# A change to a kernel

A Trainium2 kernel in raw Bass. Each change is traced through the code before it is run; then its result is given, and at the end why.

## The inputs

The reference program's inputs, by name, type and shape:

~~~text
x: float32 [32, 128, 128]
ctx_768: float32 [32, 120, 96]
g_xattn: float32 [2]
g_ffn: float32 [2]
L0_xattn_Wq: float32 [128, 128]
L0_xattn_bq: float32 [128]
L0_xattn_Wk: float32 [96, 128]
L0_xattn_bk: float32 [128]
L0_xattn_Wv: float32 [96, 128]
L0_xattn_bv: float32 [128]
L0_xattn_Wo: float32 [128, 128]
L0_xattn_bo: float32 [128]
L0_ffn_gate_w: float32 [64, 128]
L0_ffn_gate_bias: float32 [64]
L0_ffn_eg_w: float32 [64, 64, 128]
L0_ffn_eu_w: float32 [64, 64, 128]
L0_ffn_ed_w: float32 [64, 128, 64]
L0_ffn_sg_w: float32 [128, 128]
L0_ffn_su_w: float32 [128, 128]
L0_ffn_sd_w: float32 [128, 128]
L1_xattn_Wq: float32 [128, 1024]
L1_xattn_Wk: float32 [96, 1024]
L1_xattn_Wv: float32 [96, 1024]
L1_xattn_Wo: float32 [1024, 128]
L1_xattn_bo: float32 [128]
L1_ffn_g1: float32 [128]
L1_ffn_g2: float32 [128]
L1_ffn_w_down: float32 [128, 64]
L1_ffn_wq: float32 [64, 64]
L1_ffn_wk: float32 [64, 64]
L1_ffn_wv: float32 [64, 64]
L1_ffn_w_up: float32 [64, 128]
L1_ffn_router_w: float32 [128, 8]
L1_ffn_w1: float32 [8, 128, 256]
L1_ffn_w2: float32 [8, 256, 128]
L1_ffn_w3: float32 [8, 128, 256]
~~~

## The kernel

This version passes the check below. Parts that the changes do not touch are left out, as marked.

~~~python
from contextlib import ExitStack, contextmanager
import numpy as np
import concourse.bass as bass
from concourse import mybir
F32 = mybir.dt.float32
F32R = mybir.dt.float32r
F16 = mybir.dt.float16
BF16 = mybir.dt.bfloat16
I32 = mybir.dt.int32
ALU = mybir.AluOpType
ACT = mybir.ActivationFunctionType
AX = mybir.AxisListType
P = 128
NB = 32
NQ = NB // 4
D = 128
# ... lines 17 to 19 left out
HG = 4
NG = H // HG
# ... lines 22 to 25 left out
E0, I0 = 64, 64
E1, I1 = 8, 256
LAT = 64
def wait(eng, sem, count):
    if isinstance(count, int) and count <= 0:
        return
    eng.wait_ge(sem, count)
# ... lines 33 to 40 left out
def keep_low(eng, low, x, high):
    return eng.tensor_tensor(low.bitcast(F32R), x, high, ALU.subtract)
def split_product(pe, out, w, x, start=True, stop=True):
    pe.matmul(out, w[0].bitcast(F32R), x[0].bitcast(F32R), start=start, stop=False)
    pe.matmul(out, w[1].bitcast(F32R), x[0].bitcast(F32R), start=False, stop=False)
    return pe.matmul(out, w[0].bitcast(F32R), x[1].bitcast(F32R), start=False, stop=stop)
def build(nc, x, ctxT, gx, gf, w, consts, out, stop_after=99):
    top = ExitStack()
    with top:
        def sb(name, shape, dt=F32, ctx=top):
            return ctx.enter_context(nc.sbuf_tensor(name, shape, dt))
        in_use = []
        def sem(name):
            in_use.append(nc.alloc_semaphore(name))
            return in_use[-1]
# ... lines 56 to 59 left out
        banks = top.enter_context(nc.psum_tensor("bank", [P, 8, 512], F32))
        bank = [banks[:, i, :] for i in range(8)]
        X = sb("X", [P, NB, D])
        XC = sb("XC", [P, NB, D])
        stat = sb("stat", [P, 4, NB])
        ident = sb("ident", [P, P])
# ... lines 66 to 72 left out
        small = {}
# ... lines 74 to 84 left out
        b_combD = nc.dram_tensor("b_comb", (E0, NB * P), F32, kind="Internal").ap()
        e_combD = nc.dram_tensor("e_comb", (E1, NB * P), F32, kind="Internal").ap()
# ... lines 87 to 100 left out
        def load(eng, dst, src, s):
            eng.dma_start(dst, src).then_inc(s, 16)
            if s is s_load:
                loads.append(1)
# ... lines 105 to 108 left out
            def sync(sp):
                for q in range(4):
                    load(sp, X[:, 8 * q:8 * q + 8, :], x[8 * q:8 * q + 8].rearrange("b t d -> t b d"), s_xload)
                load(sp, ident[:], consts["ident"], s_load)
                load(sp, headsel[:], consts["headsel"], s_load)
                load(sp, maxsel[:], consts["maxsel"], s_load)
                load(sp, rope[:], consts["rope"], s_load)
                load(sp, causal[:], consts["causal"], s_load)
                load(sp, causalT[:], consts["causalT"], s_load)
                load(sp, wkT[:], w["c_wkT"].rearrange("(h p) e -> p h e", p=C_DH), s_load)
                load(sp, wqT[:], w["c_wqT"].rearrange("(h p) d -> p h d", p=C_DH), s_load)
                load(sp, c_wo[:], w["c_wo"].rearrange("(j p) d -> p j d", p=P), s_load)
                for t, name in ((bo1, "c_bo"), (bv0, "a_bv"), (gb0, "a_gbias")):
                    load(sp, t[:], w[name].partition_broadcast(P), s_load)
            @staticmethod
            def scalar(act):
                load(act, gates[:, 0:2], gx.partition_broadcast(P), s_load)
                load(act, gates[:, 2:4], gf.partition_broadcast(P), s_load)
                load(act, bo0[:], w["a_bo"].partition_broadcast(P), s_load)
                for name in small_names:
                    load(act, small[name][:], w[name], s_load)
                act.wait_ge(s_load, all_loads)
                act.activation(tg[:], gates[:], ACT.Tanh).then_inc(s_tg, 1)
                for g in range(NG):
                    act.wait_ge(s_mt, g + 1)
                    act.activation(mT[:, HG * g:HG * g + HG, :], bank[g][0:DC, :].rearrange("p (h d) -> p h d", h=HG),
                                   ACT.Copy, scale=C_DH ** -0.5)
# ... lines 136 to 164 left out
        def stats(tag, bias=None, second=False, src=X, setup=None):
# ... lines 166 to 237 left out
            def __init__(self, tag, ctx, banks, gain=None, lookahead=1):
                self.xn = [sb(f"{tag}_xn{i}", [P, 4, D], ctx=ctx) for i in range(2)]
                self.xs = [sb(f"{tag}_xs{i}", [P, 512], ctx=ctx) for i in range(2)]
                self.banks, self.gain = banks, gain
                self.s_scaled = sem(tag + "_scaled")
                self.s_turned = sem(tag + "_turned")
                self.s_xs = sem(tag + "_xs")
                self.s_used = sem(tag + "_xs_used")
# ... lines 246 to 264 left out
        def quads_ahead(eng, before, body, most=2):
# ... lines 266 to 279 left out
        def attend_both_ways(tag, ctx, Q, K, V, nk, wo, dst, sums=None):
# ... lines 281 to 346 left out
            with nc.Block() as block:
# ... lines 348 to 401 left out
                def _(pe):
# ... lines 403 to 407 left out
                    def score_phase(t, v, groups, bt, vt, turned):
# ... lines 409 to 412 left out
                        for qp, kp in ((0, 0), (0, 1), (1, 0)):
# ... lines 414 to 419 left out
                            if has(bt):
                                for g in turned:
                                    rows = group_rows(g)
# ... lines 423 to 426 left out
                    def shift(u, groups):
                        for g in groups:
                            rows = group_rows(g)
# ... lines 430 to 485 left out
                def _(act):
# ... lines 487 to 496 left out
                    def body(t, v):
# ... lines 498 to 502 left out
                        if has(t - 1):
                            act.wait_ge(s_mt, t)
                            wait(act, s_shB, t - 2)
                            for h in range(HG):
                                i = act.activation(mrow[1 - u][:, h, :].bitcast(F32R), side_b[:, 0:P], ACT.Copy,
                                                   scale=maxsel[:, h:h + 1])
# ... lines 509 to 524 left out
                def _(dve):
# ... lines 526 to 543 left out
                    def body(t, v):
# ... lines 545 to 565 left out
                        if has(t):
# ... lines 567 to 569 left out
                            parts = mz[u][:].rearrange("p (g c) -> p g c", g=NG)
# ... lines 571 to 604 left out
        K = [sb(f"a_K_{part}", [P, NB * P], ctx=att) for part in ("high", "low")]
        V = sb("a_V", [NKV, NB * D], ctx=att)
        own = ExitStack()
# ... lines 608 to 623 left out
        with nc.Block() as block:
# ... lines 625 to 661 left out
            def _(act):
                def body(q, u, ahead):
# ... lines 664 to 670 left out
                    act.activation(qt[u][:], q_b[u][:], ACT.Identity, scale=A_SCALE, bias=small["a_bq"][:, 0:1],
                                   accum_out=sums[:, bass.ds(NQ + q, 1)]).then_inc(s_qcopy, 1)
                quads_ahead(act, lambda: norm.copy(act, 0, 0), body, 1)
            @block.vector
            def _(dve):
# ... lines 676 to 679 left out
                def body(q, u, ahead):
                    dve.wait_ge(s_k, q + 1)
                    wait(dve, s_klow, q - 1)
                    dve.tensor_scalar(kt[u][:, :, 0:NKV], k_b[u][:, 0:4 * NKV].rearrange("p (b k) -> p b k", b=4),
                                      small["a_bk"][:, 0:1], None, ALU.add).then_inc(s_kcopy, 1)
# ... lines 685 to 692 left out
                    keep_high(dve, Q[0][:, bass.ds(q * 512, 512)], qt[u][:]).then_inc(s_qhigh, 1)
                quads_ahead(dve, before, body)
        own.close()
        own = ExitStack()
        attend_both_ways("a_att", own, Q, K, V, NKV, small["a_wo"], X, sums)
        own.close()
# ... lines 699 to 711 stand in the diff
            gu = [sb(f"{tag}_gu{i}", [P, 512], ctx=own) for i in range(2)]
            hid = [sb(f"{tag}_hid{i}", [P, 512], ctx=own) for i in range(2)]
            hid_high = [sb(f"{tag}_hid_high{i}", [P, 512], ctx=own) for i in range(4)]
            hid_low = [sb(f"{tag}_hid_low{i}", [P, 512], ctx=own) for i in range(4)]
            gate_b, up_b, down_b = bank[0:4], bank[4:6], bank[6:8]
            s_w = [sem(f"{tag}_weights{i}") for i in range(2)]
# ... lines 718 to 722 left out
            s_gu = sem(tag + "_gated")
            s_wh = sem(tag + "_weights_high")
            s_wl = sem(tag + "_weights_split")
# ... lines 726 to 744 left out
            def unit(gr, c, k, per=1):
                return gr * (32 // per) + c * (4 // per) + k // per
# ... lines 747 to 763 stand in the diff
                            for r in range(2):
                                rows = combD[bass.ds(gr * 8 + half * 4, 4), c * 512:(c + 1) * 512]
                                sp.dma_start(comb[k][64 * r:64 * r + 64],
                                             rows.rearrange("(u r) t -> r u t", r=2)[r].partition_broadcast(64))\
                                    .then_inc(s_c[k], 16)
                        else:
                            sp.dma_start(comb[k][:], combD[bass.ds(gr * 2 + half, 1), c * 512:(c + 1) * 512]
                                         .partition_broadcast(P)).then_inc(s_c[k], 16)
                    def group(gr, wb, last=False):
                        for c in range(NQ):
# ... lines 774 to 783 stand in the diff
                        with stepped(sp, 2, groups - 2, 2) as gr:
                            group(gr, 0)
                            group(gr + 1, 1)
                    group(groups - 2, 0)
# ... lines 788 to 804 stand in the diff
                        for j in range(8):
                            n = unit(gr, c, j)
                            pool.wait_ge(s_hh, n + 1)
                            wait(pool, s_d, n - 3)
                            keep_low(pool, hid_low[j % 4][:], hid[j % 2][:], hid_high[j % 4][:]).then_inc(s_h, 1)
# ... lines 810 to 813 left out
                def _(pe):
                    def down(gr, c, k, wb):
# ... lines 816 to 821 left out
                        split_product(pe, down_b[(k // 4) % 2][:], [t[:, u * D:(u + 1) * D] for t in wds[wb]],
                                      (hid_high[k % 4][:], hid_low[k % 4][:]), start=(u == 0),
                                      stop=(u == 3)).then_inc(s_d, 1)
                    def pair(gr, c, wb, before, prepare=False):
                        for j in range(8):
                            n = unit(gr, c, j)
# ... lines 828 to 834 stand in the diff
                            wait(pe, s_gu, n - 1)
                            split_product(pe, up_b[j % 2][:], [t[:, u * P:(u + 1) * P] for t in wus[wb]],
                                          x_parts).then_inc(s_u, 1)
                            if j >= 3:
                                down(gr, c, j - 3, wb)
# ... lines 840 to 845 left out
                def _(act):
                    def high_hidden(n, k):
                        act.wait_ge(s_p, n + 1)
                        wait(act, s_d, n - 3)
                        act.activation(hid_high[k % 4][:].bitcast(F32R), hid[k % 2][:], ACT.Copy).then_inc(s_hh, 1)
                    def pair(gr, c, wb, before, prepare=False):
                        for j in range(8):
                            n = unit(gr, c, j)
                            act.wait_ge(s_g, n + 1)
                            act.activation(gate_b[j % 4][:], gate_b[j % 4][:], ACT.Silu).then_inc(s_silu, 1)
# ... lines 856 to 860 left out
                def _(dve):
                    def add(gr, c, k):
# ... lines 863 to 868 left out
                        dve.tensor_tensor(y, down_b[(k // 4) % 2][:], y, ALU.add).then_inc(s_y, 1)
                    def pair(gr, c, wb, before, prepare=False):
                        for j in range(8):
                            n = unit(gr, c, j)
                            dve.wait_ge(s_u, n + 1)
                            if j % 2 == 0:
                                dve.wait_ge(s_c[j // 2], (gr * 8 + c + 2) * 8 * per)
                            wait(dve, s_p, n - 1)
                            dve.tensor_tensor(gu[j % 2][:], up_b[j % 2][:], comb[j // 2][:, (j % 2) // share, :],
                                              ALU.mult).then_inc(s_gu, 1)
                            dve.wait_ge(s_gu, n + 1)
                            dve.wait_ge(s_silu, n + 1)
                            wait(dve, s_h, n - 1)
                            dve.tensor_tensor(hid[j % 2][:], gate_b[j % 4][:], gu[j % 2][:], ALU.mult).then_inc(s_p, 1)
                            if prepare and j % 2 == 1 and j < 6:
# ... lines 884 to 891 stand in the diff
                    add(groups - 1, NQ - 2, 7)
            own.close()
        def add_experts(tag, YT, gate, store):
# ... lines 895 to 900 left out
            with nc.Block() as block:
                @block.scalar
                def _(act):
                    def body(q, u):
                        wait(act, s_t, q - 1)
                        act.activation(ys[u][:], YT[:, bass.ds(q * 512, 512)], ACT.Copy,
                                       scale=gate).then_inc(s_ys, 1)
# ... lines 908 to 918 left out
                def _(dve):
                    def body(q, u):
                        dve.wait_ge(s_t, q + 1)
                        d = X[:, bass.ds(q * 4, 4), :].rearrange("p b d -> p (b d)")
                        dve.tensor_tensor(d, bank[u][:], d, ALU.add).then_inc(s_x, 1)
                    over_quads(dve, body)
                if store:
                    @block.sync
                    def _(sp):
                        def body(q, u):
                            sp.wait_ge(s_x, q + 1)
                            sp.dma_start(out[bass.ds(q * 4, 4)].rearrange("b t d -> t b d"),
                                         X[:, bass.ds(q * 4, 4), :]).then_inc(s_st, 16)
# ... lines 932 to 935 left out
        def pad_top(pool, t, first, total, last_sem):
# ... lines 937 to 955 stand in the diff
            s_root = sem(tag + "_root_set")
            s_rs = sem(tag + "_rstd")
            s_shift = sem(tag + "_shift_ready")
            s_scaled = sem(tag + "_scaled")
# ... lines 960 to 963 left out
            s_logit = sem(tag + "_logits")
            s_cb = sem(tag + "_comb_ready")
            s_ct = sem(tag + "_comb_turned")
            s_cc = sem(tag + "_comb_copied")
            turn_b = bank[0:2]
            logits = [bank[2 + i][:, 0:4 * ne] for i in range(2)]
# ... lines 970 to 988 stand in the diff
                        for b in range(4 * q, 4 * q + 4):
                            i = dve.bn_stats(bn[:, b, :], src[:, b, :])
                        i.then_inc(s_bn, 1)
                    def gather_stats(q):
                        dve.wait_ge(s_bn, q + 1)
                        for b in range(4 * q, 4 * q + 4):
                            i = dve.bn_aggr(mv[:, b, :], bn[:, b, :])
                        i.then_inc(s_mv, 1)
                    def variance(q):
# ... lines 998 to 1004 stand in the diff
                            dve.tensor_tensor(shift[:, part], mv[:, part, 0], mv[:, part, 0], ALU.mult).then_inc(s_shift, 1)
                    def mean_square(q):
                        part = slice(4 * q, 4 * q + 4)
                        if not centred:
# ... lines 1009 to 1015 stand in the diff
                            gather_stats(t - 1)
                        if 0 <= t - 2 < NQ:
# ... lines 1018 to 1023 stand in the diff
                    pool.memset(root[:], -0.5).then_inc(s_root, 1)
                    pool_setup(pool)
                    pool.wait_ge(s_root, 1)
                    def roots(q):
# ... lines 1028 to 1036 stand in the diff
                        chunk = slice(q * 512, q * 512 + 512)
# ... lines 1038 to 1066 stand in the diff
                        act.wait_ge(s_turned, q + 1)
                        act.activation(XT[0][:, q * 512:q * 512 + 512].bitcast(F32R), turn_b[u][:], ACT.Copy,
                                       **kw).then_inc(s_xhigh, 1)
                        wait(act, s_xt, q - 1)
# ... lines 1071 to 1080 stand in the diff
                        if 0 <= t - 1 < NQ:
# ... lines 1082 to 1092 stand in the diff
                        u = q % 2
# ... lines 1094 to 1100 stand in the diff
                        pe.wait_ge(s_xs, q + 1)
                        wait(pe, s_scored, q - 1)
                        for j in range(4):
                            i = pe.matmul(logits[u][:, j * ne:(j + 1) * ne], xs[u][:, j * P:(j + 1) * P], gateT[:],
                                          start=True, stop=True)
                        i.then_inc(s_logit, 1)
                    def turn_comb(q):
                        u = q % 2
                        pe.wait_ge(s_cb, q + 1)
                        pe.wait_ge(s_xs, NQ)
                        wait(pe, s_cc, q - 1)
                        for k in range(turns):
                            i = pe.transpose(turned_comb[u][:, k * P:(k + 1) * P],
                                             comb[q][:].rearrange("p j e -> p (j e)")[:, k * P:(k + 1) * P], ident[:])
                        i.then_inc(s_ct, 1)
                    for t in range(NQ + 1):
                        if t < NQ:
# ... lines 1118 to 1130 stand in the diff
                self.eng, self.s, self.n = eng, s, start
            def carried(self, i):
# ... lines 1133 to 1136 left out
                self.n = self.n + 1
                self.eng.wait_ge(self.s, self.n)
        moe = ExitStack()
# ... lines 1140 to 1145 stand in the diff
        gs = sb("b_gs", [P, 4, G0 + 4], ctx=own)
        gr_ = sb("b_gr", [P, 4, G0 + 4], ctx=own)
        g8 = sb("b_g8", [P, 4, 8], ctx=own)
        ms = sb("b_ms", [P, 4, E0 + 2], ctx=own)
        mr = sb("b_mr", [P, 4, E0 + 2], ctx=own)
        m8 = sb("b_m8", [P, 4, 8], ctx=own)
        cw = [sb(f"b_cw{i}", [P, 4, E0], ctx=own) for i in range(NQ)]
        ssum = sb("b_ssum", [P, NQ, 4], ctx=own)
        s_sig = sem("b_sigmoid")
# ... lines 1155 to 1158 left out
        def b_scores(logits, s_logit, s_cb):
            def dve_scores(dve):
                chain = Chain(dve, s_bv, 0)
                dve.wait_ge(s_pad, 2)
                for q in range(NQ):
# ... lines 1164 to 1182 left out
                    chain(dve.scalar_tensor_tensor(cw[q][:], mr[:, :, 0:E0], -BIG, ms[:, :, 0:E0], ALU.is_equal, ALU.mult))
                    chain(dve.tensor_reduce(ssum[:, q, :], cw[q][:], AX.X, ALU.add))
                    chain(dve.tensor_scalar(ssum[:, q, :], ssum[:, q, :], 1e-8, None, ALU.add))
                    dve.reciprocal(ssum[:, q, :], ssum[:, q, :]).then_inc(s_rc, 1)
            def act_scores(act, q):
# ... lines 1188 to 1205 stand in the diff
        sh_low = [sb(f"sh_hid_low{i}", [P, 512], ctx=own) for i in range(2)]
        sh_w = [[sb(f"sh_w{i}_{part}", [P, P], ctx=own) for part in ("high", "low")] for i in range(3)]
        s_swh = sem("sh_weights_high")
        s_swl = sem("sh_weights_split")
        s_gu = sem("sh_gate_up")
        s_sil = sem("sh_gate_up_stored")
        s_shp = sem("sh_product")
        s_shh = sem("sh_hidden_high")
        s_shl = sem("sh_hidden_split")
        s_sd = sem("sh_down")
# ... lines 1216 to 1222 stand in the diff
                    for k in range(3):
                        keep_high(pool, sh_w[k][0][:], cls.weights[k][:]).then_inc(s_swh, 1)
                        pool.wait_ge(s_swh, k + 1)
                        keep_low(pool, sh_w[k][1][:], cls.weights[k][:], sh_w[k][0][:]).then_inc(s_swl, 1)
                if 0 <= t < NQ:
                    u = t % 2
                    pool.wait_ge(s_sil, t + 1)
                    pool.tensor_tensor(sh_up[u][:], sh_up[u][:], sh_gate[u][:], ALU.mult).then_inc(s_shp, 1)
                if 0 <= t - 1 < NQ:
                    u = (t - 1) % 2
                    pool.wait_ge(s_shh, t)
                    keep_low(pool, sh_low[u][:], sh_up[u][:], sh_high[u][:]).then_inc(s_shl, 1)
            @classmethod
# ... lines 1236 to 1248 stand in the diff
                    return
# ... lines 1250 to 1275 stand in the diff
        if stop_after == 2:
            return dump()
        stats("c_stat", bias=bo1)
        att = ExitStack()
        XT = [sb(f"c_XT_{part}", [P, NB * P], ctx=att) for part in ("high", "low")]
        own = ExitStack()
        norm = Norm("cn", own, bank[0:2])
        s_xhigh = sem("cn_high")
        with nc.Block() as block:
# ... lines 1285 to 1288 left out
            def _(act):
                def body(q, u):
                    act.wait_ge(norm.s_turned, q + 1)
                    act.activation(XT[0][:, bass.ds(q * 512, 512)].bitcast(F32R), bank[u][:], ACT.Copy).then_inc(s_xhigh, 1)
                over_quads(act, body)
            @block.vector
            def _(dve):
                def low(q, u):
                    dve.wait_ge(s_xhigh, q + 1)
                    chunk = bass.ds(q * 512, 512)
                    keep_low(dve, XT[1][:, chunk], bank[u][:], XT[0][:, chunk]).then_inc(norm.s_xs, 1)
# ... lines 1300 to 1309 left out
        own = ExitStack()
        def parts(name, shape, count=None):
            if count is None:
                return [sb(f"{name}_{part}", shape, ctx=own) for part in ("high", "low")]
# ... lines 1314 to 1322 left out
        shift = sb("c_shift", [P, 8, HG], ctx=own)
# ... lines 1324 to 1326 left out
        key_b, side_b, score_b, turn_b, out_b = bank[0], bank[1], bank[2:4], bank[4:6], bank[6:8]
        s_cs = [sem(f"c_ctx_loaded{i}") for i in range(2)]
        s_wh = sem("c_weights_high")
        s_wl = sem("c_weights_split")
# ... lines 1331 to 1337 left out
        s_shift = sem("c_shift_ready")
# ... lines 1339 to 1358 left out
        with nc.Block() as block:
# ... lines 1360 to 1471 left out
            def _(act):
                act.wait_ge(s_vzero, 1)
                def slot(bb, j):
# ... lines 1475 to 1488 left out
                    if here(bb, j - 1):
# ... lines 1490 to 1494 left out
                        for h in range(HG):
                            i = act.activation(prob[k][:, h, :], score_b[g % 2][:, h * NKV:(h + 1) * NKV], ACT.Exp,
                                               bias=shift[:, k, h:h + 1], accum_out=sums[:, k, h:h + 1])
# ... lines 1498 to 1556 left out
        own = ExitStack()
# ... lines 1558 to 1561 left out
        part = [sb(f"d_part{i}", [P, 4, 512], ctx=own) for i in range(2)]
        s_wh = sem("d_wrot_high_ready")
        s_wl = sem("d_wrot_split")
# ... lines 1565 to 1571 left out
        with nc.Block() as block:
# ... lines 1573 to 1587 left out
            def _(pe):
                def down(q, u):
# ... lines 1590 to 1636 left out
            def _(dve):
                def low_latents(q, u):
                    dve.wait_ge(s_lh, q + 1)
                    keep_low(dve, lat[u][LAT:P], bank[2][LAT:P, :], lat[u][LAT:P]).then_inc(s_lat, 1)
                def before():
                    keep_high(dve, wrot_high[:].rearrange("p k d -> p (k d)"), small["d_rot"][:]).then_inc(s_wh, 1)
# ... lines 1643 to 1645 left out
                def body(q, u, ahead):
                    wait(dve, s_sum, 2 * q - 2)
                    for k in range(4):
# ... lines 1649 to 1651 left out
                        dve.tensor_tensor(part[u][:, k, :].rearrange("p (b t) -> p b t", b=4),
                                          bank[4 + k][:].rearrange("p (b t) -> p b t", b=4),
                                          rope[:, k, :].unsqueeze(1).broadcast_to([P, 4, P]), ALU.mult).then_inc(s_part, 1)
# ... lines 1655 to 1658 left out
        own = ExitStack()
        attend_both_ways("dt", own, QT, KT, V, P, small["d_up8"], Z)
        own.close()
        att.close()
        moe = ExitStack()
# ... lines 1664 to 1669 stand in the diff
        mx = sb("e_max", [P, NQ, 4], ctx=own)
        pr = sb("e_probs", [P, 4, E1 + 6], ctx=own)
        pm = sb("e_matched", [P, 4, E1 + 6], ctx=own)
        p8 = sb("e_p8", [P, 4, 8], ctx=own)
        ew = [sb(f"e_w{i}", [P, 4, 32], ctx=own) for i in range(NQ)]
        es = sb("e_sum", [P, 2 * NQ, 4], ctx=own)
        s_lg = sem("e_shifted")
# ... lines 1677 to 1680 left out
        s_res = sem("e_residual")
        E_STEPS = 8
        def e_scores(logits, s_logit, s_cb):
            def dve_scores(dve):
                chain = Chain(dve, s_ev, 0)
                def shifted(q):
                    dve.wait_ge(s_logit, q + 1)
                    l = logits[q % 2].rearrange("p (j e) -> p j e", j=4)
                    dve.tensor_reduce(mx[:, q, :], l, AX.X, ALU.max).then_inc(s_mx, 1)
                    dve.wait_ge(s_mx, q + 1)
                    wait(dve, s_ex, q - 1)
                    dve.tensor_tensor(lg[q % 2][:], l, mx[:, q, :].unsqueeze(2).broadcast_to([P, 4, E1]),
                                      ALU.subtract).then_inc(s_lg, 1)
                dve.wait_ge(s_epad, 1)
                shifted(0)
                for q in range(NQ):
# ... lines 1697 to 1712 left out
                    dve.tensor_tensor(w, w, es[:, NQ + q, :].unsqueeze(2).broadcast_to([P, 4, E1]), ALU.mult).then_inc(s_cb, 1)
            def act_scores(act, q):
                act.wait_ge(s_lg, q + 1)
                wait(act, s_ev, (q - 2) * E_STEPS + 3)
# ... lines 1717 to 1736 stand in the diff
    head = (np.arange(P) % 32) // 8
    headsel = (head[:, None] == np.arange(HG)[None, :]).astype(np.float32)
# ... lines 1739 to 1780 left out
def kernel(stop_after=99, **inputs):
# ... lines 1782 to 1792 left out
    m, weights, consts = declare(main), declare(w), declare(constants())
# ... lines 1794 to 1797 left out
~~~

## The check

Each version is built for the chip and then run in the instruction-level simulator with its race detector on. The run must end, and the outputs must be finite and agree with the reference within bounds. A version can fail by a data race, a semaphore race, a deadlock, NaN or inf, wrong values, a read of memory that it has not written, or a refusal by the build. The simulator fills memory that was never written with NaN and refuses most reads of bytes that still belong to an earlier tile.

## Change 1, to the kernel above

~~~diff
--- before.py
+++ after.py
@@ -699,13 +699,35 @@
         att.close()
         if stop_after == 1:
             return dump()
-        def experts(tag, XT, combD, s_stored, wg, wu, wd, units, share, start_from_zero, YT):
+        class ExpertWeights:
+            def __init__(self, ctx, tag, gate, up, down):
+                self.sources = gate, up, down
+                self.whole = [sb(f"{tag}_w_{k}", [P, 512], ctx=ctx) for k in ("gate", "up", "down")]
+                self.parts = [[[sb(f"{tag}_{k}_{part}{i}", [P, 512], ctx=ctx) for part in ("high", "low")] for i in range(2)]
+                              for k in ("wg", "wu", "wd")]
+                self.s_first = sem(tag + "_first_weights")
+                self.s_high = sem(tag + "_first_weights_high")
+            def load(self, sp, gr, s):
+                for k in range(2):
+                    sp.dma_start(self.whole[k][:], self.sources[k][:, bass.ds(gr * 512, 512)]).then_inc(s, 16)
+                sp.dma_start(self.whole[2][:].rearrange("p (u d) -> p u d", u=4),
+                             self.sources[2][bass.ds(gr * 512, 512)].rearrange("(u p) d -> p u d", p=P)).then_inc(s, 16)
+            def sync(self, sp):
+                self.load(sp, 0, self.s_first)
+            def scalar(self, act):
+                act.wait_ge(self.s_first, 48)
+                for k in range(3):
+                    i = act.activation(self.parts[k][0][0][:].bitcast(F32R), self.whole[k][:], ACT.Copy)
+                i.then_inc(self.s_high, 1)
+            def gpsimd(self, pool):
+                pool.wait_ge(self.s_high, 1)
+                for k in range(3):
+                    keep_low(pool, self.parts[k][0][1][:], self.whole[k][:], self.parts[k][0][0][:])
+        def experts(tag, XT, combD, s_stored, weights, units, share, start_from_zero, YT):
             own = ExitStack()
             groups = units // 4
-            whole = [sb(f"{tag}_w_{k}", [P, 512], ctx=own) for k in ("gate", "up", "down")]
-            wgs = [[sb(f"{tag}_wg_{part}{i}", [P, 512], ctx=own) for part in ("high", "low")] for i in range(2)]
-            wus = [[sb(f"{tag}_wu_{part}{i}", [P, 512], ctx=own) for part in ("high", "low")] for i in range(2)]
-            wds = [[sb(f"{tag}_wd_{part}{i}", [P, 512], ctx=own) for part in ("high", "low")] for i in range(2)]
+            whole = weights.whole
+            wgs, wus, wds = weights.parts
             per = 2 // share
             comb = [XC[:, 8 * i:8 * i + 4 * per, :].rearrange("p b d -> p (b d)")
                     .rearrange("p (e t) -> p e t", t=512) for i in range(4)]
@@ -747,17 +769,13 @@
             with nc.Block() as block:
                 @block.sync
                 def _(sp):
-                    def weights(gr, wb):
+                    def load_weights(gr, wb):
                         wait(sp, s_d, gr * 32 - 32)
-                        if isinstance(gr, int) and gr == 1:
-                            sp.wait_ge(s_wl, 3)
-                        for dst, src in ((whole[0], wg), (whole[1], wu)):
-                            sp.dma_start(dst[:], src[:, bass.ds(gr * 512, 512)]).then_inc(s_w[wb], 16)
-                        sp.dma_start(whole[2][:].rearrange("p (u d) -> p u d", u=4),
-                                     wd[bass.ds(gr * 512, 512)].rearrange("(u p) d -> p u d", p=P))\
-                            .then_inc(s_w[wb], 16)
+                        weights.load(sp, gr, s_w[wb])
                     def spread(gr, c, half):
                         n = gr * 32 + c * 4 + half * 2
+                        if isinstance(gr, int) and gr == 0:
+                            sp.wait_ge(s_stored[c % 2], (c // 2 + 1) * 64)
                         wait(sp, s_p, n - 6)
                         k = (c % 2) * 2 + half
                         if share == 1:
@@ -774,10 +792,7 @@
                             for half in range(2):
                                 spread(gr, c, half)
                             if c == 1 and not last:
-                                weights(gr + 1, 1 - wb)
-                    weights(0, 0)
-                    for k in range(2):
-                        sp.wait_ge(s_stored[k], 32 * NQ)
+                                load_weights(gr + 1, 1 - wb)
                     group(0, 0)
                     group(1, 1, last=groups == 2)
                     if groups > 4:
@@ -788,17 +803,15 @@
                     group(groups - 1, 1, last=True)
                 def high_weights(dve, gr, wb, k):
                     if k == 0:
-                        dve.wait_ge(s_w[wb], (gr - wb) * 24 + 48)
+                        dve.wait_ge(s_w[wb], (gr - wb) * 24 + 48 * wb)
                         wait(dve, s_d, gr * 32 - 32)
                     keep_high(dve, (wgs, wus, wds)[k][wb][0][:], whole[k][:]).then_inc(s_wh, 1)
                 def low_weights(pool, gr, wb, k):
                     t = (wgs, wus, wds)[k][wb]
-                    pool.wait_ge(s_wh, gr * 3 + k + 1)
+                    pool.wait_ge(s_wh, gr * 3 + k - 2)
                     keep_low(pool, t[1][:], whole[k][:], t[0][:]).then_inc(s_wl, 1)
                 @block.gpsimd
                 def _(pool):
-                    for k in range(3):
-                        low_weights(pool, 0, 0, k)
                     if start_from_zero:
                         pool.memset(YT[:], 0.0).then_inc(s_zero, 1)
                     def pair(gr, c, wb, before, prepare=False):
@@ -828,7 +841,7 @@
                             u = j % 4
                             x_parts = [t[:, bass.ds((c + j // 4) * 512, 512)] for t in XT]
                             if j == 0 and isinstance(c, int) and c == 0:
-                                pe.wait_ge(s_wl, gr * 3 + 3)
+                                wait(pe, s_wl, gr * 3)
                             wait(pe, s_p, n - 3)
                             split_product(pe, gate_b[j % 4][:], [t[:, u * P:(u + 1) * P] for t in wgs[wb]],
                                           x_parts).then_inc(s_g, 1)
@@ -884,8 +897,6 @@
                                 high_weights(dve, gr + 1, 1 - wb, j // 2)
                             if (j - 4) % 4 == 3 and (j >= 4 or before is not None):
                                 add(gr, c, j - 4)
-                    for k in range(3):
-                        high_weights(dve, 0, 0, k)
                     if start_from_zero:
                         dve.wait_ge(s_zero, 1)
                     walk(dve, pair)
@@ -937,19 +948,22 @@
             for k in range(first, total):
                 i = pool.memset(t[:, :, k:k + 1], BIG * (k - first + 1))
             i.then_inc(last_sem, 1)
-        def settle(tag, ctx, src, centred, gain, XT, combD, s_stored, gateT, ne, comb, scores, shared=None):
+        def settle(tag, ctx, src, dst, gain, XT, combD, s_stored, gateT, ne, comb, scores, weights, shared=None):
+            centred = dst is not None
             bn = sb(f"{tag}_bn", [P, NB, 6], ctx=ctx)
             mv = sb(f"{tag}_mv", [P, NB, 2], ctx=ctx)
             var = sb(f"{tag}_var", [P, NB], ctx=ctx)
             rstd = sb(f"{tag}_rstd", [P, NB], ctx=ctx)
             shift = sb(f"{tag}_shift", [P, NB], ctx=ctx)
-            negmean = sb(f"{tag}_negmean", [P, NB], ctx=ctx)
             root = sb(f"{tag}_root", [P, 4], ctx=ctx)
-            xn = [sb(f"{tag}_xn{i}", [P, 4, D], ctx=ctx) for i in range(2)]
+            if centred:
+                xn = [dst[:, 4 * i:4 * i + 4, :] for i in range(NQ)]
+            else:
+                xn = [sb(f"{tag}_xn{i}", [P, 4, D], ctx=ctx)[:] for i in range(2)] * (NQ // 2)
             xs = [sb(f"{tag}_xs{i}", [P, 512], ctx=ctx) for i in range(2)]
             width = comb[0].shape[2]
             turns = 4 * width // P
-            stage = [sb(f"{tag}_stage{i}", [P, turns * P], ctx=ctx) for i in range(2)]
+            stage = [sb(f"{tag}_stage{i}", [P, turns * P], ctx=ctx) for i in range(NQ)]
             s_bn = sem(tag + "_tile_stats")
             s_mv = sem(tag + "_mean_and_variance")
             s_var = sem(tag + "_variance_ready")
@@ -970,19 +984,18 @@
             turned_comb = [bank[i][:, 0:turns * P] for i in range(2)]
             kw = {} if gain is None else {"scale": gain[:, 0:1]}
             with nc.Block() as block:
-                dve_scores, act_scores, pool_scores, pool_setup, s_scored = scores(logits, s_logit, s_cb)
+                dve_scores, act_scores, pool_scores, pool_last, pool_setup, s_scored = scores(logits, s_logit, s_cb)
                 @block.sync
                 def _(sp):
+                    weights.sync(sp)
                     for q in range(NQ):
                         sp.wait_ge(s_cc, q + 1)
                         for j in range(4):
                             per = P // width
                             rows = (j % per) * width
                             sp.dma_start(combD[:, q * 512 + j * P:q * 512 + (j + 1) * P],
-                                         stage[q % 2][rows:rows + ne, (j // per) * P:(j // per + 1) * P])\
+                                         stage[q][rows:rows + ne, (j // per) * P:(j // per + 1) * P])\
                                 .then_inc(s_stored[q % 2], 16)
-                    for k in range(2):
-                        sp.wait_ge(s_stored[k], 32 * NQ)
                 @block.vector
                 def _(dve):
                     def tile_stats(q):
@@ -998,7 +1011,6 @@
                         part = slice(4 * q, 4 * q + 4)
                         if centred:
                             dve.wait_ge(s_mv, q + 1)
-                            dve.tensor_scalar(negmean[:, part], mv[:, part, 0], -1.0, None, ALU.mult)
                             dve.tensor_scalar(var[:, part], mv[:, part, 1], EPS, None, ALU.add).then_inc(s_var, 1)
                         else:
                             dve.wait_ge(s_mv, q + 1)
@@ -1009,7 +1021,15 @@
                             dve.wait_ge(s_shift, q + 1)
                             dve.scalar_tensor_tensor(var[:, part], shift[:, part], EPS, mv[:, part, 1], ALU.add,
                                                      ALU.add).then_inc(s_var, 1)
-                    for t in range(NQ + 3):
+                    def centre(q):
+                        if centred:
+                            dve.wait_ge(s_rs, q + 1)
+                            for j in range(4):
+                                b = 4 * q + j
+                                i = dve.tensor_scalar(xn[q][:, j, :], src[:, b, :], mv[:, b, 0:1], rstd[:, b:b + 1],
+                                                      ALU.subtract, ALU.mult)
+                            i.then_inc(s_scaled, 1)
+                    for t in range(NQ + 4):
                         if t < NQ:
                             tile_stats(t)
                         if 0 <= t - 1 < NQ:
@@ -1018,6 +1038,8 @@
                             variance(t - 2)
                         if 0 <= t - 3 < NQ:
                             mean_square(t - 3)
+                        if 0 <= t - 4 < NQ:
+                            centre(t - 4)
                     dve_scores(dve)
                 @block.gpsimd
                 def _(pool):
@@ -1028,9 +1050,6 @@
                         part = slice(4 * q, 4 * q + 4)
                         pool.wait_ge(s_var, q + 1)
                         pool.tensor_tensor(rstd[:, part], var[:, part], root[:], ALU.pow).then_inc(s_rs, 1)
-                        if centred:
-                            pool.wait_ge(s_rs, q + 1)
-                            pool.tensor_tensor(shift[:, part], negmean[:, part], rstd[:, part], ALU.mult).then_inc(s_shift, 1)
                     def low_tokens(q):
                         pool.wait_ge(s_xhigh, q + 1)
                         pool.wait_ge(s_xs, q + 1)
@@ -1038,29 +1057,27 @@
                         keep_low(pool, XT[1][:, chunk], xs[q % 2][:], XT[0][:, chunk]).then_inc(s_xt, 1)
                     roots(0)
                     roots(1)
-                    for t in range(NQ + 7):
+                    for t in range(NQ + 6):
                         if t + 2 < NQ:
                             roots(t + 2)
                         if t < NQ:
                             low_tokens(t)
-                        pool_scores(pool, t - 1)
+                        if t == 6:
+                            weights.gpsimd(pool)
+                        pool_scores(pool, t)
                         if shared is not None:
-                            shared.gpsimd(pool, t - 6)
+                            shared.gpsimd(pool, t - 5)
+                        pool_last(pool, t - 5)
                 @block.scalar
                 def _(act):
                     def scale(q):
-                        u = q % 2
+                        if centred:
+                            return
                         act.wait_ge(s_rs, q + 1)
-                        if centred:
-                            act.wait_ge(s_shift, q + 1)
                         wait(act, s_turned, q - 1)
                         for j in range(4):
                             b = 4 * q + j
-                            if centred:
-                                i = act.activation(xn[u][:, j, :], src[:, b, :], ACT.Identity, scale=rstd[:, b:b + 1],
-                                                   bias=shift[:, b:b + 1])
-                            else:
-                                i = act.activation(xn[u][:, j, :], src[:, b, :], ACT.Copy, scale=rstd[:, b:b + 1])
+                            i = act.activation(xn[q][:, j, :], src[:, b, :], ACT.Copy, scale=rstd[:, b:b + 1])
                         i.then_inc(s_scaled, 1)
                     def store_tokens(q):
                         u = q % 2
@@ -1071,10 +1088,8 @@
                         wait(act, s_logit, q - 1)
                         act.activation(xs[u][:], turn_b[u][:], ACT.Copy, **kw).then_inc(s_xs, 1)
                     def stage_comb(q):
-                        u = q % 2
                         act.wait_ge(s_ct, q + 1)
-                        wait(act, s_stored[u], (q - u) * 32)
-                        act.activation(stage[u][:], turned_comb[u], ACT.Copy).then_inc(s_cc, 1)
+                        act.activation(stage[q][:], turned_comb[q % 2], ACT.Copy).then_inc(s_cc, 1)
                     for t in range(NQ + 2):
                         if t < NQ:
                             scale(t)
@@ -1082,11 +1097,14 @@
                             store_tokens(t - 1)
                         if 0 <= t - 2 < NQ:
                             act_scores(act, t - 2)
-                    for q in range(NQ + 2):
+                    weights.scalar(act)
+                    for q in range(NQ + 3):
+                        if shared is not None:
+                            shared.scalar(act, q)
                         if q < NQ:
                             stage_comb(q)
                         if shared is not None:
-                            shared.scalar(act, q)
+                            shared.scalar_behind(act, q)
                 @block.tensor
                 def _(pe):
                     def turn(q):
@@ -1094,7 +1112,7 @@
                         pe.wait_ge(s_scaled, q + 1)
                         wait(pe, s_xs, q - 1)
                         for j in range(4):
-                            i = pe.transpose(turn_b[u][:, j * P:(j + 1) * P], xn[u][:, j, :], ident[:])
+                            i = pe.transpose(turn_b[u][:, j * P:(j + 1) * P], xn[q][:, j, :], ident[:])
                         i.then_inc(s_turned, 1)
                     def logits_of(q):
                         u = q % 2
@@ -1118,13 +1136,15 @@
                             turn(t)
                         if 0 <= t - 1 < NQ:
                             logits_of(t - 1)
-                    for q in range(NQ + 1):
+                    if shared is not None:
+                        pe.wait_ge(s_scored, NQ)
+                    for q in range(NQ + 2):
                         if shared is not None:
                             shared.tensor_first(pe, q, s_xt)
                         if q < NQ:
                             turn_comb(q)
                         if shared is not None:
-                            shared.tensor_second(pe, q - 1)
+                            shared.tensor_second(pe, q - 2)
         token = sb("token", [P, 1])
         class Chain:
             def __init__(self, eng, s, start):
@@ -1140,6 +1160,7 @@
         XT = [sb(f"b_XT_{part}", [P, NB * P], ctx=moe) for part in ("high", "low")]
         YT = sb("b_YT", [P, NB * P], ctx=moe)
         s_stored = [sem(f"b_comb_stored{i}") for i in range(2)]
+        weights = ExpertWeights(moe, "b_moe", w["b_wgT"], w["b_wuT"], w["b_wdT"])
         own = ExitStack()
         G0 = 8
         sc = [sb(f"b_sc{i}", [P, 4, E0], ctx=own) for i in range(NQ)]
@@ -1188,18 +1209,19 @@
                 act.wait_ge(s_logit, q + 1)
                 act.activation(sc[q][:].rearrange("p j e -> p (j e)"), logits[q % 2], ACT.Sigmoid).then_inc(s_sig, 1)
             def pool_scores(pool, q):
-                if 0 <= q < NQ:
+                if 1 <= q <= NQ:
+                    q = q - 1
                     pool.wait_ge(s_sig, q + 1)
                     pool.tensor_tensor(sc[q][:], sc[q][:], gb0[:].unsqueeze(1).broadcast_to([P, 4, E0]), ALU.add).then_inc(s_sc, 1)
-                if 0 <= q - 2 < NQ:
-                    k = q - 2
+            def pool_last(pool, k):
+                if 0 <= k < NQ:
                     pool.wait_ge(s_rc, k + 1)
                     pool.tensor_tensor(cw[k][:], cw[k][:], ssum[:, k, :].unsqueeze(2).broadcast_to([P, 4, E0]),
                                        ALU.mult).then_inc(s_cb, 1)
             def pool_setup(pool):
                 pad_top(pool, gs, G0, G0 + 4, s_pad)
                 pad_top(pool, ms, E0, E0 + 2, s_pad)
-            return dve_scores, act_scores, pool_scores, pool_setup, s_sig
+            return dve_scores, act_scores, pool_scores, pool_last, pool_setup, s_sig
         sh_gate = [sb(f"sh_gate{i}", [P, 512], ctx=own) for i in range(2)]
         sh_up = [sb(f"sh_up{i}", [P, 512], ctx=own) for i in range(2)]
         sh_high = [sb(f"sh_hid_high{i}", [P, 512], ctx=own) for i in range(2)]
@@ -1216,7 +1238,7 @@
         s_sy = sem("sh_copied")
         class Shared:
             weights = [small[name] for name in ("sgT", "suT", "sdT")]
-            gate_b, up_b, down_b = bank[4], bank[5], bank[6:8]
+            gate_b, up_b, down_b = (bank[4], bank[2]), (bank[5], bank[3]), bank[6:8]
             @classmethod
             def gpsimd(cls, pool, t):
                 if t == -1:
@@ -1236,13 +1258,14 @@
             def tensor_first(cls, pe, q, s_xt):
                 if not 0 <= q < NQ:
                     return
+                u = q % 2
                 if q == 0:
                     pe.wait_ge(s_swl, 3)
                 pe.wait_ge(s_xt, q + 1)
-                wait(pe, s_sil, q)
+                wait(pe, s_sil, q - 1)
                 x_parts = [t[:, q * 512:q * 512 + 512] for t in XT]
-                split_product(pe, cls.gate_b[:], [t[:] for t in sh_w[0]], x_parts)
-                split_product(pe, cls.up_b[:], [t[:] for t in sh_w[1]], x_parts).then_inc(s_gu, 1)
+                split_product(pe, cls.gate_b[u], [t[:] for t in sh_w[0]], x_parts)
+                split_product(pe, cls.up_b[u], [t[:] for t in sh_w[1]], x_parts).then_inc(s_gu, 1)
             @classmethod
             def tensor_second(cls, pe, q):
                 if not 0 <= q < NQ:
@@ -1250,26 +1273,29 @@
                 u = q % 2
                 pe.wait_ge(s_shl, q + 1)
                 wait(pe, s_sy, q - 1)
-                split_product(pe, cls.down_b[u][:], [t[:] for t in sh_w[2]], (sh_high[u][:], sh_low[u][:])).then_inc(s_sd, 1)
+                split_product(pe, cls.down_b[u], [t[:] for t in sh_w[2]], (sh_high[u][:], sh_low[u][:])).then_inc(s_sd, 1)
             @classmethod
             def scalar(cls, act, t):
                 if t < NQ:
                     u = t % 2
                     act.wait_ge(s_gu, t + 1)
-                    wait(act, s_sd, t - 1)
-                    act.activation(sh_gate[u][:], cls.gate_b[:], ACT.Silu)
-                    act.activation(sh_up[u][:], cls.up_b[:], ACT.Copy).then_inc(s_sil, 1)
+                    wait(act, s_shl, t - 1)
+                    act.activation(sh_gate[u][:], cls.gate_b[u], ACT.Silu)
+                    act.activation(sh_up[u][:], cls.up_b[u], ACT.Copy).then_inc(s_sil, 1)
+            @classmethod
+            def scalar_behind(cls, act, t):
                 if 0 <= t - 1 < NQ:
                     u = (t - 1) % 2
                     act.wait_ge(s_shp, t)
+                    wait(act, s_sd, t - 2)
                     act.activation(sh_high[u][:].bitcast(F32R), sh_up[u][:], ACT.Copy).then_inc(s_shh, 1)
-                if 0 <= t - 2 < NQ:
-                    u = (t - 2) % 2
-                    act.wait_ge(s_sd, t - 1)
-                    act.activation(YT[:, (t - 2) * 512:(t - 1) * 512], cls.down_b[u][:], ACT.Copy).then_inc(s_sy, 1)
-        settle("b_route", own, X, True, None, XT, b_combD, s_stored, small["a_gate"], E0, cw, b_scores, Shared)
+                if 0 <= t - 3 < NQ:
+                    u = (t - 3) % 2
+                    act.wait_ge(s_sd, t - 2)
+                    act.activation(YT[:, (t - 3) * 512:(t - 2) * 512], cls.down_b[u], ACT.Copy).then_inc(s_sy, 1)
+        settle("b_route", own, X, XC, None, XT, b_combD, s_stored, small["a_gate"], E0, cw, b_scores, weights, Shared)
         own.close()
-        experts("b_moe", XT, b_combD, s_stored, w["b_wgT"], w["b_wuT"], w["b_wdT"], E0 * I0 // P, 1, False, YT)
+        experts("b_moe", XT, b_combD, s_stored, weights, E0 * I0 // P, 1, False, YT)
         add_experts("b_add", YT, tg[:, 2:3], False)
         moe.close()
         renew_semaphores()
@@ -1664,6 +1690,7 @@
         XT = [sb(f"e_XT_{part}", [P, NB * P], ctx=moe) for part in ("high", "low")]
         YT = sb("e_YT", [P, NB * P], ctx=moe)
         s_stored = [sem(f"e_comb_stored{i}") for i in range(2)]
+        weights = ExpertWeights(moe, "e_moe", w["e_wg"], w["e_wu"], w["e_wd"])
         own = ExitStack()
         ex = [sb(f"e_exp{i}", [P, 4, E1], ctx=own) for i in range(2)]
         lg = [sb(f"e_logit{i}", [P, 4, E1], ctx=own) for i in range(2)]
@@ -1717,20 +1744,22 @@
                 act.activation(ex[q % 2][:], lg[q % 2][:], ACT.Exp).then_inc(s_ex, 1)
                 act.activation(Z[:, 4 * q:4 * q + 4, :], Z[:, 4 * q:4 * q + 4, :], ACT.Copy, scale=tg[:, 3:4]).then_inc(s_res, 1)
             def pool_scores(pool, q):
-                if 0 <= q < NQ:
-                    part = slice(4 * q, 4 * q + 4)
-                    pool.wait_ge(s_res, q + 1)
+                if 1 <= q <= NQ:
+                    part = slice(4 * q - 4, 4 * q)
+                    pool.wait_ge(s_res, q)
                     pool.tensor_tensor(X[:, part, :].rearrange("p b d -> p (b d)"),
                                        X[:, part, :].rearrange("p b d -> p (b d)"), Z[:, part, :].rearrange("p b d -> p (b d)"),
                                        ALU.add)
+            def pool_last(pool, k):
+                pass
             def pool_setup(pool):
                 for q in range(NQ):
                     pool.memset(ew[q][:], 0.0)
                 pad_top(pool, pr, E1, E1 + 6, s_epad)
-            return dve_scores, act_scores, pool_scores, pool_setup, s_lg
-        settle("e_route", own, XC, False, small["g2"], XT, e_combD, s_stored, small["d_router"], E1, ew, e_scores)
+            return dve_scores, act_scores, pool_scores, pool_last, pool_setup, s_lg
+        settle("e_route", own, XC, None, small["g2"], XT, e_combD, s_stored, small["d_router"], E1, ew, e_scores, weights)
         own.close()
-        experts("e_moe", XT, e_combD, s_stored, w["e_wg"], w["e_wu"], w["e_wd"], E1 * I1 // P, I1 // P, True, YT)
+        experts("e_moe", XT, e_combD, s_stored, weights, E1 * I1 // P, I1 // P, True, YT)
         add_experts("e_add", YT, tg[:, 3:4], True)
         moe.close()
 def constants():
~~~

### Trace

1. Hunks in order.
- `ExpertWeights`: new holder of `whole`, `parts`, `s_first`, `s_high`; loads and splits group 0.
- `experts` head: takes `weights`; `wgs, wus, wds = weights.parts`.
- sync of `experts`: `load_weights`; the final `s_stored` wait becomes a per-chunk wait in `spread` for `gr == 0`.
- `high_weights`/`low_weights`/pe: counts for `s_w`, `s_wh`, `s_wl` drop group 0.
- `settle`: `dst`, `xn` views of XC when centred, `stage` grows from 2 to NQ, end-of-sync waits on `s_stored` removed.
- dve: new `centre`; pool: `pool_scores(t)`, `shared.gpsimd(t - 5)`, `pool_last(t - 5)`, weights at `t == 6`.
- act: `scale` returns when centred; `stage_comb` loses its `s_stored` wait; `shared.scalar`, `stage_comb`, `shared.scalar_behind` per q.
- pe: `s_scored` wait, `tensor_second(q - 2)`.
- b scores: `pool_last` split off. `Shared`: gate and up banks doubled, new waits.
- e scores and calls adapted.

2. Weight counts. `s_w[wb]` waits `(gr - wb) * 24 + 48 * wb`: gr=1, wb=1 gives 48; gr=2, wb=0 gives 48; gr=3, wb=1 gives 96. Group 0 no longer increments `s_w[0]`, and each load adds 3*16 = 48, so these match. Pool's `gr * 3 + k - 2` gives 1, 2, 3 for gr=1. The pe wait is 0 for gr=0 (skipped) and 3 for gr=1. All agree.

3. The front loop of `settle` for the b call. `centre(q)` on dve waits `s_rs`, q+1. Pool issues `roots(0)`, `roots(1)`, then `roots(t+2)`, so `roots(7)` falls at t=5. `low_tokens(t)` needs `s_xhigh` and `s_xs`, from act's `store_tokens(t)`, which waits `s_xt` at q-1. For q=7 that is 6, reached by `low_tokens(5)` at pool t=5. So if pool stops after `low_tokens(5)`, act can still run `store_tokens(7)` and `act_scores(7)`. Nothing sticks before pool reaches t=5.

4. Pool t=4 and t=5. At t=4, `shared.gpsimd(pool, -1)` splits the shared weights and `s_swl` becomes 3. At t=5, `shared.gpsimd(pool, 0)` waits `s_sil` 1. Act gives it from `shared.scalar(act, 0)`, after `weights.scalar`, which waits only for three DMAs on `s_first` (48). That call waits `s_gu` 1, from pe's `tensor_first(0)`, which needs `s_scored` 8 (all sigmoids, done by act), `s_swl` 3 and `s_xt` 1. All are available. The second branch, `0 <= t - 1`, is skipped for t=0. Then `pool_last(pool, 0)` waits `s_rc` 1; its score `sc[0]` was added at t=1 by `pool_scores(1)`. `s_cb` becomes 1.

5. First trip of the back loops, q=0. Pe: `turn_comb(0)` waits `s_cb` 1, satisfied, so `s_ct` becomes 1; `tensor_second(-2)` returns. Act: `stage_comb(0)` waits `s_ct` 1, satisfied; `scalar_behind(act, 0)` does nothing, since t-1 = -1.

6. Second trip, q=1, against pool t=6. Pool: `low_tokens(6)` passes because `s_xhigh` 7 and `s_xs` 7 come from act's front loop. `weights.gpsimd` passes `s_high` 1, which act gave in step 4. `pool_scores(6)` waits `s_sig` 6, satisfied. Next is `shared.gpsimd(pool, 1)`: `pool.wait_ge(s_sil, t + 1)`, that is 2. Act's `scalar(act, 1)` waits `s_gu` 2; pe's `tensor_first(1)` needs `s_xt` 2 and no `s_sil` (q-1 = 0). So `s_sil` reaches 2 and `s_shp` reaches 2.

7. Same call, second branch: `0 <= t - 1 < NQ` holds for t=1, so `pool.wait_ge(s_shh, t)` wants 1. Who increments `s_shh`? Only `scalar_behind`, at `t - 1 = 0`, that is act's q=1 trip. In that trip the order is `shared.scalar(act, q)`, `stage_comb(q)`, `shared.scalar_behind(act, q)`. So act must first pass `stage_comb(1)`: `act.wait_ge(s_ct, q + 1)`, that is 2.

8. `s_ct` reaches 2 through pe's `turn_comb(1)`, which waits `pe.wait_ge(s_cb, q + 1)`, also 2. In the b call `s_cb` is incremented only in `pool_last`, for k=1 by `pool_last(pool, t - 5)` at t=6. That line stands after `shared.gpsimd(pool, t - 5)` in the same trip. Pool is therefore held at `s_shh` 1 before it can issue k=1. The cycle is pool (`s_shh` 1) → act (`s_ct` 2) → pe (`s_cb` 2) → pool.

9. Can something else break the cycle? dve's `b_scores` ends with `reciprocal` on `s_rc`; its `cw[q]` chain increments `s_bv`, since `Chain` is built on it. `b_scores` receives `s_cb`, but among the lines shown only `pool_last` uses it; lines 1164 to 1182 are left out and precede the final normalisation, which `pool_last` performs. Engine queues are in program order, and the Trainium skill's architecture page says each engine has its own stream and synchronizes only through semaphores, so pool cannot skip past its wait. The cycle holds on every schedule. In the old order `pool_scores(t - 1)` with `k = q - 2` finished k=4 by the trip of `shared.gpsimd(1)` at t=7, which is the slack the new order loses.

10. Remaining places, briefly. `stage` is now NQ deep and `stage_comb` has no `s_stored` wait, so the stores of q=0 and q=2 may both be in flight on `s_stored[0]`. `spread` then waits 64 for c=0 while up to 256 are outstanding. The Trainium skill's DMA page warns that two DMAs sharing one semaphore can fill each other's count. That is a possible semaphore race, but sp stands at `s_cc` 2 and never reaches `experts`.

11. Also `own.close()` frees `stage` while stores may be reading it. For the e call the sizes put `stage` near 15 KiB into `own`, under `hid_high`/`hid_low` of `experts`. This too is later than the stall. The new PSUM banks of `Shared` (`bank[2]`, `bank[3]`) hold logits; pe's `s_scored` NQ wait covers act's sigmoid reads of them.

12. Weighing: the cycle of steps 6 to 8 is certain and falls in the first `settle`, before the waits of step 10 or the reuse of step 11. The forecast is that pool, act and pe stop at `s_shh` 1, `s_ct` 2 and `s_cb` 2, with sp held at `s_cc` 2: a deadlock.

Verdict before the run: it deadlocks (chance of passing: 3 in 100).

### Result

The version deadlocked.

~~~text
DeadlockException: Deadlock detected!
simulate(): machine quiescent with 21 timeline(s) still parked — deadlock:
  core 0 I-2813: parked on SemWait { wait: SyncWait { sync_type: semaphore, id: 193, ant_name: Some("b_route_comb_copied"), wait_mode: sem_ge_imm, wait_value: Some(2), wait_reg: None }, receive_overhead_ns: 0 }
  core 0 I-3207: parked on SemWait { wait: SyncWait { sync_type: semaphore, id: 166, ant_name: Some("b_biased"), wait_mode: sem_ge_imm, wait_value: Some(7), wait_reg: None }, receive_overhead_ns: 7 }
  core 0 I-3361: parked on SemWait { wait: SyncWait { sync_type: semaphore, id: 175, ant_name: Some("sh_hidden_high"), wait_mode: sem_ge_imm, wait_value: Some(1), wait_reg: None }, receive_overhead_ns: 35 }
[cut]
~~~

## Trying a fix

Step 8 holds: the `sh_hidden_high` wait for 1 is pool's, `b_route_comb_copied` 2 is sp's, `b_biased` 7 is dve's; the rest is cut. `pool_last` must precede `shared.gpsimd`. Steps 10 and 11 leave stores unordered on `s_stored` and unfinished at `own.close()`; both are mended too.

~~~diff
--- before.py
+++ after.py
@@ -991,4 +991,5 @@
                     for q in range(NQ):
                         sp.wait_ge(s_cc, q + 1)
+                        wait(sp, s_stored[q % 2], (q - q % 2) * 32)
                         for j in range(4):
                             per = P // width
@@ -997,4 +998,6 @@
                                          stage[q][rows:rows + ne, (j // per) * P:(j // per + 1) * P])\
                                 .then_inc(s_stored[q % 2], 16)
+                    for k in range(2):
+                        sp.wait_ge(s_stored[k], 32 * NQ)
                 @block.vector
                 def _(dve):
@@ -1066,7 +1069,7 @@
                             weights.gpsimd(pool)
                         pool_scores(pool, t)
+                        pool_last(pool, t - 5)
                         if shared is not None:
                             shared.gpsimd(pool, t - 5)
-                        pool_last(pool, t - 5)
                 @block.scalar
                 def _(act):
~~~

At `t = k + 5`, `pool_last` now gives `s_cb` k + 1 before pool waits for `s_shh` k, so pe and act can finish trip k. Its own `s_rc` wait needs only scores already biased. The sp waits count 64 per chunk, order increments on each `s_stored`, and total 256 before `stage` is freed; act still never waits for a store. No space or semaphore is added. A fault in left-out lines or later phases remains the main risk. Chance of passing: 82 in 100.

The patched version passed the check.

The run confirms that `pool_last` ahead of `shared.gpsimd` cures the cycle; the patched version was not run on a chip. "must precede" is too strong: raising `s_shh` in act before `stage_comb(q)` would do too. Giving "`b_biased` 7" to dve, and what `s_rc` needs, guess at left-out lines. No run tested the sp waits alone. The restored end wait gives up the last stores' overlap with `experts`, and makes `spread`'s waits redundant.

## Why change 1 failed

The rule is that a wait can only be met by an increment that does not itself stand behind that wait. It comes from each engine issuing its own stream in order, with only semaphores between engines. The old kernel had the `s_shh` wait too, but at t=7, when `s_cb` was already 5. A chip would hang as well: the Trainium skill's page on debugging hangs names an unsatisfiable set of semaphore waits as a cause (not run).

The trace in hindsight. The forecast was right. Steps 6 to 8 decided it, and they hold.

Step 9 rests in part on left-out lines for the claim that nothing else raises `s_cb`.

Step 10 named a possible second fault: stores of several chunks shared `s_stored[0]`, up to 256. The failing run never reached it. In the patched version sp waits for the earlier chunk's stores on a semaphore before it issues the next chunk's there, so the later increments are ordered after the ones counted. The end wait for all 256 would also do for `spread` without those waits, since no store is then outstanding; the pass does not show that the waits inside the loop are needed.

Step 11, reuse of `stage` while stores may be in flight, assumes an allocator layout. The patched version waits for all stores at the end of `settle`, so its pass does not show whether that doubt was real.

To carry over. When a change reorders per-engine loops that hand work to each other, follow each wait to the call that raises its count, and check that this call does not itself stand behind something that the waiting engine issues only after that wait, in the same trip or a later one.
